# A change to a kernel

A Trainium2 kernel in raw Bass. Each change is traced through the code before it is run; then its result is given, and at the end why.

## The inputs

From the reference program:

~~~python
kernel_name = 'mk_cond_resid_d4_seqx_r4_86da14'
~~~

The reference program's inputs, by name, type and shape:

~~~text
x: float32 [64, 64, 512]
itok_B_1_198: int32 [64]
itok_B_0_3: int32 [64]
itok_Bx257_0_4111: int32 [64, 257]
itok_B_37_3939: int32 [64]
itok_B_0_6: int32 [64]
L0_cond_weights: float32 [200, 64, 64]
L1_cond_W_base: float32 [512, 512]
L1_cond_Wt: float32 [512, 512]
L1_cond_A: float32 [4, 16, 512]
L1_cond_B_w: float32 [4, 512, 16]
L1_cond_Wp: float32 [512, 512]
L1_cond_scaling: float32 [4]
L2_cond_Wq: float32 [512, 512]
L2_cond_Wk: float32 [256, 512]
L2_cond_Wv: float32 [256, 512]
L2_cond_Wo: float32 [512, 512]
L2_cond_q_norm_scale: float32 [64]
L2_cond_k_norm_scale: float32 [64]
L2_cond_k_blocks: float32 [4112, 4, 16, 64]
L2_cond_v_blocks: float32 [4112, 4, 16, 64]
L3_cond_W: float32 [512, 512]
L3_cond_A: float32 [8, 16, 512]
L3_cond_Bm: float32 [8, 512, 16]
L3_cond_scalings: float32 [8]
~~~

## The kernel

This version passes the check below. Parts that the changes do not touch are left out, as marked.

~~~python
from contextlib import ExitStack
import numpy as np
import concourse.bass as bass
from concourse import mybir
F32, F32R, I32 = mybir.dt.float32, mybir.dt.float32r, mybir.dt.int32
ALU, ACT, AX = mybir.AluOpType, mybir.ActivationFunctionType, mybir.AxisListType
B, T, D = 64, 64, 512
PAIRS = B // 2
KC = D // 128
H, G, HD = 8, 4, 64
NBLK, BLOCK, WINDOW = 257, 16, 256
NCACHE = 16 * NBLK
MAXPOS = NBLK * BLOCK
CONDS = 200
R = 16
E1, E3 = 4, 8
WR = T // BLOCK + 1
RD = 21
NE = WR * B
JQ = RD * 4
OQ = BLOCK // 4
ROW = OQ * G * HD
NPOS = RD * BLOCK
SKIP = float(1 << 20)
MASKED = 1e30
KEY = 1024
EPS = 1e-6
SCALE = 256.0 ** -0.5
def program(nc, t):
    with ExitStack() as whole:
        pk = nc.dram_tensor("patched_k", (NE * 4, ROW), F32).ap()
        pv = nc.dram_tensor("patched_v", (NE * 4, ROW), F32).ap()
        q_dram = nc.dram_tensor("q_rows", (PAIRS, 128, H * HD), F32).ap()
        x2_dram = nc.dram_tensor("x2_t", (PAIRS, 128, KC * 128), F32).ap()
        def keep(name, shape, dt=F32):
            return whole.enter_context(nc.sbuf_tensor(name, shape, dt))
# ... lines 37 to 48 left out
        with ExitStack() as early:
            def early_t(name, shape, dt=F32):
                return early.enter_context(nc.sbuf_tensor(name, shape, dt))
# ... lines 52 to 65 left out
def prepare(nc, ctx, t, s, w, pk, pv):
    def sb(name, shape, dt=F32):
        return ctx.enter_context(nc.sbuf_tensor(f"prep_{name}", shape, dt))
    def sem(name):
        return ctx.enter_context(nc.semaphore(f"prep_{name}"))
# ... lines 71 to 74 left out
    cols = sb("cols", [128, 4])
# ... lines 76 to 88 left out
    first = sb("first", [128, RD + WR])
# ... lines 90 to 99 left out
    ps = [ctx.enter_context(nc.psum_tensor(f"prep_ps{i}", [128, 512], F32)) for i in range(4)]
# ... lines 101 to 103 left out
    step, pe_step, dist_ready = sem("step"), sem("pe_step"), sem("dist_ready")
# ... lines 105 to 115 left out
            def link(ins, mark=None):
                n[0] += 1
                ins.then_inc(step, 1)
                dve.wait_ge(step, n[0])
                if mark:
                    marks[mark] = n[0]
# ... lines 122 to 208 left out
            link(v.tensor_scalar(s["half"][:], frow[:, 7, :], 0.25, None, ALU.add))
            link(v.tensor_scalar(s["mask1"][:], frow[:, 2, :], cols[:, 1:2], sc1[:, 0:1], ALU.is_equal, ALU.mult))
            link(v.tensor_scalar(s["mask3"][:], frow[:, 3, :], cols[:, 2:3], sc3[:, 0:1], ALU.is_equal, ALU.mult))
# ... lines 212 to 234 left out
        def _(sp):
            for dst, name in smalls:
                sp.dma_start(dst[:], t[name]).then_inc(small_in, 16)
            sp.dma_start(later[:], t["later"]).then_inc(later_in, 16)
            for dst, name in ((wt, "wt"), (at, "at"), (bt, "bt"), (wpt, "wpt")):
                sp.dma_start(dst[:], t[name]).then_inc(lora_in, 16)
            for dst, name in ((s["wo"], "wot"), (s["a3"], "a3t"), (s["b3"], "b3"), (w["normscale"], "normscale")):
                sp.dma_start(dst[:], t[name]).then_inc(keep_in, 16)
            sp.wait_ge(keep_in, 64)
            for n in range(2 * WR * 2):
                table_out = (pk, pv)[n % 2].rearrange("(j b q) f -> j q b f", j=WR, q=4)
                j, half = divmod(n // 2, 2)
                sp.wait_ge(blk_in[n % 4], 16 * (n // 4) + 16)
                for q2 in range(2):
                    sp.dma_start(table_out[j, 2 * half + q2], blkbuf[n % 4][64 * q2:64 * q2 + 64, :])\
                        .then_inc(blk_out[n % 4], 16)
            for i in range(4):
                sp.wait_ge(blk_out[i], 32 * 5)
        @block.scalar
        def _(act):
            for n, (name, h, _, _) in enumerate(split_w[0:2]):
                act.dma_start(stage[n][:], t[name]).then_inc(stage_in[n], 16)
            act.wait_ge(step, marks["keyed"])
            for j in range(RD + WR):
                nc.scalar.activation(dist[:, j, :], key[:], ACT.Abs, bias=keyed[:, j:j + 1]).then_inc(dist_ready, 1)
            for n, (name, h, _, _) in enumerate(split_w):
                if n < 2:
                    continue
                act.wait_ge(stage_free, n - 1)
                act.dma_start(stage[n % 2][:], t[name]).then_inc(stage_in[n % 2], 16)
        @block.gpsimd
        def _(pool):
            pool.wait_ge(step, marks["init_idx"])
            for n in range(2 * WR * 2):
                j, half = divmod(n // 2, 2)
                if n >= 4:
                    pool.wait_ge(blk_out[n % 4], 32 * (n // 4))
                src = t["k_rows"] if n % 2 == 0 else t["v_rows"]
                pool.indirect_dma_start(blkbuf[n % 4][:], None, src,
                                        bass.IndirectOffsetOnAxis(ap=init_idx[:, j, half:half + 1], axis=0),
                                        bounds_check=NCACHE * 4 - 1, oob_is_err=False).then_inc(blk_in[n % 4], 16)
        @block.tensor
        def _(pe):
            pe.wait_ge(lora_in, 64)
            for m in range(KC):
                for k in range(KC):
                    mm = pe.matmul(ps[0][:, m * 64:m * 64 + 64], wt[:, k, m * 128:m * 128 + 128], at[:, k, :],
                                   start=(k == 0), stop=(k == KC - 1))
            mm.then_inc(pe_step, 1)
            for d in range(2):
                for k in range(KC):
                    mm = pe.matmul(ps[1][64 * d:64 * d + 64, :], bt[:, k, :], wpt[:, k, :],
                                   start=(k == 0), stop=(k == KC - 1))
            mm.then_inc(pe_step, 1)
            pe.wait_ge(step, marks["diag"])
            for j in range(WR):
                mm = pe.matmul(ps[2][:, j * B:j * B + B], ones[:, :], diag[:, j, :], start=True, stop=True)
            mm.then_inc(pe_step, 1)
            pe.wait_ge(step, marks["over"])
            for j in range(WR):
                for j2 in range(WR):
                    mm = pe.matmul(ps[3][0:B, j * BLOCK:j * BLOCK + BLOCK], over[:, j2, j * B:j * B + B],
                                   valid[:, j2, :], start=(j2 == 0), stop=(j2 == WR - 1))
            mm.then_inc(pe_step, 1)
            pe.wait_ge(step, marks["quarter"])
            for c in range(2):
                mm = pe.transpose(ps[2][0:JQ, c * B:c * B + B], quarter[:, c, :], s["ident"][0:B, 0:B])
            mm.then_inc(pe_step, 1)
            pe.wait_ge(step, marks["move"])
            pe.transpose(ps[3][:, 128:128 + B], move[:].rearrange("b a t -> b (a t)"),
                         s["ident"][0:B, 0:B]).then_inc(pe_step, 1)
def project(nc, ctx, t, s, w, pk, pv, q_dram, x2_dram):
    GP = 4
    TURNS = PAIRS // GP
    N = GP * 128
    def sb(name, shape, dt=F32):
        return ctx.enter_context(nc.sbuf_tensor(f"proj_{name}", shape, dt))
    def sem(name):
        return ctx.enter_context(nc.semaphore(f"proj_{name}"))
# ... lines 314 to 322 left out
    NH = H + G
    sq, y, t1, t2 = (sb(n, [128, NH, HD]) for n in ("sq", "y", "t1", "t2"))
    ss, ms, rs = (sb(n, [128, NH]) for n in ("ss", "ms", "rs"))
    q_out = [sb(f"q_out{i}", [128, H, HD]) for i in range(2)]
    kv_out = [sb(f"kv_out{p}", [128, 2, G, HD]) for p in range(GP)]
    x1_ps = [ctx.enter_context(nc.psum_tensor(f"x1_ps{i}", [128, KC, 128], F32)) for i in range(2)]
    x2_ps = [ctx.enter_context(nc.psum_tensor(f"x2_ps{i}", [128, N], F32)) for i in range(3)]
    z_ps = ctx.enter_context(nc.psum_tensor("z_ps", [128, N], F32))
    q_bank = ctx.enter_context(nc.psum_tensor("q_bank", [128, N], F32))
    kv_bank = ctx.enter_context(nc.psum_tensor("kv_bank", [128, N], F32))
# ... lines 333 to 349 left out
    def turns(engine, body):
        body(0, 2)
        with engine.Fori(1, TURNS - 2) as i:
            body(i, 2)
        body(TURNS - 2, 1)
        body(TURNS - 1, 0)
    def wait(engine, semaphore, value):
        if not isinstance(value, int) or value > 0:
            engine.wait_ge(semaphore, value)
    def some(x, n=1):
        return slice(x, x + n) if isinstance(x, int) else bass.ds(x, n)
    with nc.Block() as block:
        @block.sync
        def _(sp):
            def load(n, p, before):
                wait(sp, x1_mm, before)
                sp.dma_start(xn[p][:], t["x_pairs"][some(n)].rearrange("a p n -> p (a n)")).then_inc(x_in[p], 16)
            def body(i, follow):
                if follow:
                    for p in range(GP):
                        load(GP * i + GP + p, p, GP * i + p + 1)
                sp.wait_ge(x2_raw, KC * i + KC)
                for p in range(GP):
                    sp.dma_start(x2_dram[some(GP * i + p)].rearrange("a p (k n) -> p (a k) n", k=KC),
                                 x2r[:, :, p * 128:p * 128 + 128]).then_inc(x2_stored, 16)
                for p in range(GP):
                    sp.wait_ge(turned, GP * i + p + 1)
                    sp.dma_start(q_dram[some(GP * i + p)].rearrange("a p n -> p (a n)"),
                                 q_out[p % 2][:].rearrange("p h d -> p (h d)")).then_inc(q_stored[p % 2], 16)
            for p in range(GP):
                load(p, p, 0)
            turns(sp, body)
            sp.wait_ge(x2_stored, 16 * PAIRS)
            for i in range(2):
                sp.wait_ge(q_stored[i], 16 * PAIRS // 2)
        @block.gpsimd
        def _(pool):
            def columns(c, i):
                for p in range(GP):
                    wait(pool, (cw_in, rope_in, kv_scattered)[c][p], (32 if c == 2 else 16) * i)
                pool.sem_inc(begun, 1)
                pool.tensor_copy(idx[c][:], s["pair_idx"][:, some(GP * i, GP), c]).then_inc(idx_ready[c], 1)
                pool.wait_ge(idx_ready[c], i + 1)
            def weights(n, p):
                wait(pool, mix_ready, n - GP + 1)
                pool.sem_inc(begun, 1)
                pool.indirect_dma_start(cw[p][:], None, t["l0w"],
                                        bass.IndirectOffsetOnAxis(ap=idx[0][:, p:p + 1], axis=0),
                                        bounds_check=CONDS * T - 1, oob_is_err=False).then_inc(cw_in[p], 16)
            def angles(n, p):
                wait(pool, turn_ready, n - GP + 1)
                pool.sem_inc(begun, 1)
                pool.indirect_dma_start(rope[p][:].rearrange("p a d -> p (a d)"), None, t["rope"],
                                        bass.IndirectOffsetOnAxis(ap=idx[1][:, p:p + 1], axis=0),
                                        bounds_check=MAXPOS - 1, oob_is_err=False).then_inc(rope_in[p], 16)
            def body(i, follow):
                columns(2, i)
                if follow > 0:
                    columns(1, i + 1)
                if follow > 1:
                    columns(0, i + 2)
                for p in range(GP):
                    n = GP * i + p
                    pool.wait_ge(turned, n + 1)
                    pool.wait_ge(squared, n + 1)
                    pool.sem_inc(begun, 1)
                    for kv in range(2):
                        pool.indirect_dma_start(positions[kv],
                                                bass.IndirectOffsetOnAxis(ap=idx[2][:, p:p + 1], axis=0),
                                                kv_out[p][:, kv].rearrange("p g d -> p (g d)"), None,
                                                bounds_check=NE * BLOCK - 1, oob_is_err=False)\
                            .then_inc(kv_scattered[p], 16)
                    if follow > 0:
                        angles(n + GP, p)
                    if follow > 1:
                        weights(n + 2 * GP, p)
            for p in range(GP):
                pool.memset(mix[p][:], 0.0).then_inc(mix_zero, 1)
            columns(0, 0)
            for p in range(GP):
                weights(p, p)
            columns(1, 0)
            for p in range(GP):
                angles(p, p)
            columns(0, 1)
            for p in range(GP):
                weights(GP + p, p)
            turns(pool, body)
            for p in range(GP):
                pool.wait_ge(kv_scattered[p], 32 * TURNS)
# ... lines 440 to 460 left out
            def lora(o):
                oc = slice(o * 128, o * 128 + 128)
                pe.matmul(x2_at[o][:], w["pbh"][:, oc], zs[:], start=False, stop=False)
                pe.matmul(x2_at[o][:], w["pbl"][:, oc], zs[:], start=False, stop=True).then_inc(x2_mm, 1)
            def body(i, follow):
                pe.wait_ge(x1_low, GP * i + GP)
                wait(pe, z_masked, i)
                for k in range(KC):
                    for m, (wa, xa) in enumerate((("awh", x1h), ("awh", x1l), ("awl", x1h))):
                        mm = pe.matmul(z_ps[:], w[wa][:, k, :], xa[:, k, :],
                                       start=(k == 0 and m == 0), stop=(k == KC - 1 and m == 2))
                mm.then_inc(z_mm, 1)
                base(i, 0)
                base(i, 1)
                base(i, 2)
                pe.wait_ge(z_low, i + 1)
                lora(0)
                lora(1)
                base(i, 3)
                lora(2)
                lora(3)
                if follow:
                    mix_tokens(i + 1, GP * i + GP, 0)
                for p in range(GP):
                    n = GP * i + p
                    if follow and p < GP - 1:
                        mix_tokens(i + 1, n + GP + 1, p + 1)
                    if p == 0:
                        pe.wait_ge(x2_low, KC * i + KC)
                    wait(pe, scaled, n - 1)
                    wait(pe, squared, n - 1)
                    tok = slice(p * 128, p * 128 + 128)
                    for out, wh, wl in ((q_ps[p % 2].rearrange("p a b -> p (a b)"), "wqh", "wql"),
                                        (kv_ps[p % 2].rearrange("p a b c -> p (a b c)"), "wkvh", "wkvl")):
                        for k in range(KC):
                            for m, (xa, wa) in enumerate(((x2h, wh), (x2l, wh), (x2h, wl))):
                                mm = pe.matmul(out, xa[:, k, tok], w[wa][:, k, :],
                                               start=(k == 0 and m == 0), stop=(k == KC - 1 and m == 2))
                    mm.then_inc(qkv_mm, 1)
# ... lines 500 to 503 left out
        def _(act):
            sc = nc.scalar
            def x1_part(n, p):
                act.wait_ge(x1_mm, n + 1)
                sc.copy(x1h[:, :, p * 128:p * 128 + 128], x1_ps[p % 2][:]).then_inc(x1_high, 1)
            def body(i, follow):
                act.wait_ge(z_masked, i + 1)
                sc.copy(zs[:], zm[:]).then_inc(z_high, 1)
                for o in range(KC):
                    act.wait_ge(x2_mm, KC * i + o + 1)
                    if o == 0:
                        wait(act, x2_stored, 16 * GP * i)
                    sc.copy(x2r[:, o, :], x2_at[o][:]).then_inc(x2_raw, 1)
                    sc.copy(x2h[:, o, :], x2_at[o][:]).then_inc(x2_high, 1)
                if follow:
                    x1_part(GP * i + GP, 0)
                for p in range(GP):
                    if follow and p < GP - 1:
                        x1_part(GP * i + GP + p + 1, p + 1)
                    act.wait_ge(qkv_mm, GP * i + p + 1)
                    wait(act, scaled, GP * i + p)
                    sc.activation(sq[:, 0:H, :], q_ps[p % 2], ACT.Square)
                    sc.activation(sq[:, H:NH, :], kv_ps[p % 2][:, 0], ACT.Square)
                    wait(act, kv_scattered[p], 32 * i)
                    sc.copy(kv_out[p][:, 1], kv_ps[p % 2][:, 1]).then_inc(squared, 1)
                    act.wait_ge(averaged, GP * i + p + 1)
                    sc.activation(rs[:], ms[:], ACT.Sqrt).then_inc(rooted, 1)
            for p in range(GP):
                x1_part(p, p)
            turns(act, body)
        @block.vector
        def _(dve):
            v = nc.vector
            def mixer(i, n, p):
                dve.wait_ge(cw_in[p], 16 * i + 16)
                wait(dve, x1_mm, n - GP + 1)
                for r in (slice(0, 64), slice(64, 128)):
                    ins = v.tensor_tensor(mix[p][r, r], cw[p][r, :], s["ident"][r, r], ALU.add)
                ins.then_inc(mix_ready, 1)
            def x1_rest(n, p):
                dve.wait_ge(x1_high, n + 1)
                tok = slice(p * 128, p * 128 + 128)
                v.tensor_tensor(x1l[:, :, tok], x1_ps[p % 2][:], x1h[:, :, tok].bitcast(F32), ALU.subtract)\
                    .then_inc(x1_low, 1)
            def norm_and_turn(i, n, p):
# ... lines 549 to 564 left out
                for k, (a, b) in enumerate(((0, H), (H, NH))):
# ... lines 566 to 568 left out
                    for u in range(2):
                        ins = v.tensor_tensor(t2[:, a:b, u * hh:u * hh + hh], y[:, a:b, hh - u * hh:HD - u * hh],
                                              turn[:, k, 1, u * hh:u * hh + hh].unsqueeze(1)
                                              .broadcast_to([128, m, hh]), ALU.mult)
                ins.then_inc(chain, 1)
                dve.wait_ge(chain, 3 * n + 3)
                wait(dve, q_stored[p % 2], 16 * (2 * i + p // 2))
# ... lines 576 to 578 left out
            def body(i, follow):
                dve.wait_ge(z_mm, i + 1)
                v.tensor_tensor(zm[:].rearrange("p (b t) -> p b t", t=T), z_ps[:].rearrange("p (b t) -> p b t", t=T),
                                s["mask1"][:, some(2 * GP * i, 2 * GP)].unsqueeze(2).broadcast_to([128, 2 * GP, T]),
                                ALU.mult).then_inc(z_masked, 1)
                dve.wait_ge(z_high, i + 1)
                v.tensor_tensor(zs[64:128, :], zm[64:128, :], zs[64:128, :].bitcast(F32), ALU.subtract)\
                    .then_inc(z_low, 1)
                if follow:
                    for p in range(GP):
                        mixer(i + 1, GP * i + GP + p, p)
                for o in range(KC):
                    dve.wait_ge(x2_high, KC * i + o + 1)
                    v.tensor_tensor(x2l[:, o, :], x2r[:, o, :], x2h[:, o, :].bitcast(F32), ALU.subtract)\
                        .then_inc(x2_low, 1)
                if follow:
                    x1_rest(GP * i + GP, 0)
                for p in range(GP):
                    if follow and p < GP - 1:
                        x1_rest(GP * i + GP + p + 1, p + 1)
                    norm_and_turn(i, GP * i + p, p)
# ... lines 600 to 605 left out
def attend(nc, ctx, t, s, pk, pv, q_dram, x2_dram):
    QUAD = 4
    def sb(name, shape, dt=F32):
        return ctx.enter_context(nc.sbuf_tensor(f"attn_{name}", shape, dt))
    def sem(name):
        return ctx.enter_context(nc.semaphore(f"attn_{name}"))
# ... lines 612 to 625 left out
    x3, x3h, x3l = sb("x3", [128, KC, 128]), sb("x3h", [128, KC, 128], F32R), sb("x3l", [128, KC, 128], F32R)
    z3 = sb("z3", [128, 128])
    outs = [sb(f"outs{i}", [128, D]) for i in range(2)]
    def pb(name):
        return ctx.enter_context(nc.psum_tensor(name, [128, 512], F32))
    kt_ps, s_ps, pt_ps = ([pb(f"{n}{i}") for i in range(2)] for n in ("kt_ps", "s_ps", "pt_ps"))
    o_ps, m_ps = pb("o_ps"), pb("m_ps")
    begun = sem("begun")
    idx_ready = sem("idx_ready")
    k_base, k_in = [sem(f"k_base{i}") for i in range(2)], [sem(f"k_in{i}") for i in range(2)]
    v_base, v_in = [sem(f"v_base{i}") for i in range(QUAD)], [sem(f"v_in{i}") for i in range(QUAD)]
    q_in, x2_in = [sem(f"q_in{i}") for i in range(2)], [sem(f"x2_in{i}") for i in range(2)]
    keys_high, keys_split, keys_mm, keys_out = (sem(n) for n in ("keys_high", "keys_split", "keys_mm", "keys_out"))
    q_high, q_split, q_mm, q_out = (sem(n) for n in ("q_high", "q_split", "q_mm", "q_out"))
# ... lines 640 to 643 left out
    values_mm, o_out = sem("values_mm"), sem("o_out")
    wo_mm, x3_sum, x3_high, x3_low = sem("wo_mm"), sem("x3_sum"), sem("x3_high"), sem("x3_low")
    z3_mm, z3_out, l3_mm, out_ready = sem("z3_mm"), sem("z3_out"), sem("l3_mm"), sem("out_ready")
    out_stored = [sem(f"out_stored{i}") for i in range(2)]
    QUADS = B // QUAD
    def quads(engine, body):
        body(0, True, False)
        with engine.Fori(1, QUADS - 1) as i:
            body(i, False, False)
        body(QUADS - 1, False, True)
    def wait(engine, semaphore, value):
        if not isinstance(value, int) or value > 0:
            engine.wait_ge(semaphore, value)
    def one(x):
        return slice(x, x + 1) if isinstance(x, int) else bass.ds(x, 1)
    with nc.Block() as block:
        @block.sync
        def _(sp):
            def load_q(pair, u, uses):
                wait(sp, q_split, uses)
                sp.dma_start(qn[u][:], q_dram[one(pair)].rearrange("a p n -> p (a n)")).then_inc(q_in[u], 16)
            def store(pair, u):
                sp.wait_ge(out_ready, pair + 1)
                sp.dma_start(t["out_pairs"][one(pair)].rearrange("a p n -> p (a n)"), outs[u][:])\
                    .then_inc(out_stored[u], 16)
            def body(i, first, last):
                for u in range(2):
                    pair = 2 * i + u
                    if not (last and u == 1):
                        load_q(pair + 1, (u + 1) % 2, pair)
                    wait(sp, x3_sum, pair - 1)
                    sp.dma_start(x2[u][:].rearrange("p k n -> p (k n)"),
                                 x2_dram[one(pair)].rearrange("a p n -> p (a n)")).then_inc(x2_in[u], 16)
                    if not first:
                        store(pair - 2, u)
            load_q(0, 0, 0)
            quads(sp, body)
            for u in range(2):
                store(PAIRS - 2 + u, u)
            for u in range(2):
                sp.wait_ge(out_stored[u], 16 * PAIRS // 2)
        @block.gpsimd
        def _(pool):
            def gather(dst, table, col, bound, done):
                pool.sem_inc(begun, 1)
                pool.indirect_dma_start(dst[:].rearrange("p o g d -> p (o g d)"), None, table, bass.IndirectOffsetOnAxis(ap=col, axis=0),
                                        bounds_check=bound, oob_is_err=False).then_inc(done, 16)
            def columns(row, r, turns):
                wait(pool, v_in[r], 16 * turns)
                pool.sem_inc(begun, 1)
                pool.tensor_copy(ridx[r][:], s["row_idx"][:, one(row), :].rearrange("p a k -> p (a k)"))\
                    .then_inc(idx_ready, 1)
                pool.wait_ge(idx_ready, row + 1)
            def keys(row, r):
                wait(pool, keys_split, G * (row - 1))
                gather(kt[r % 2], t["k_rows"], ridx[r][:, 0:1], NCACHE * 4 - 1, k_base[r % 2])
            def keys_written(row, r, uses):
                pool.wait_ge(k_base[r % 2], 16 * uses)
                gather(kt[r % 2], pk, ridx[r][:, 1:2], NE * 4 - 1, k_in[r % 2])
            def values(row, r):
                wait(pool, values_mm, 2 * (row - 3))
                gather(vt[r], t["v_rows"], ridx[r][:, 0:1], NCACHE * 4 - 1, v_base[r])
            def values_written(r, turns):
                pool.wait_ge(v_base[r], 16 * turns)
                gather(vt[r], pv, ridx[r][:, 1:2], NE * 4 - 1, v_in[r])
            def body(i, first, last):
                for r in range(QUAD):
                    b = QUAD * i + r
                    n, m = (r + 1) % QUAD, (r + 2) % QUAD
                    if not (last and r >= QUAD - 2):
                        columns(b + 2, m, i + (r + 2) // QUAD)
                        keys(b + 2, m)
                    if not (last and r == QUAD - 1):
                        values(b + 1, n)
                    if not (last and r >= QUAD - 2):
                        keys_written(b + 2, m, 2 * i + (r + 2) // 2 + 1)
                    if not (last and r == QUAD - 1):
                        values_written(n, i + 1 + (r + 1) // QUAD)
            for r in range(2):
                columns(r, r, 0)
                keys(r, r)
                keys_written(r, r, 1)
            values(0, 0)
            values_written(0, 1)
            quads(pool, body)
        @block.tensor
        def _(pe):
            def turn_probs(b, r, g):
                pe.wait_ge(normed, G * (b - 1) + g + 1)
                wait(pe, probs_out[g % 2], 2 * (b - 1) + g // 2)
                for o in range(4):
                    mm = pe.transpose(pt_ps[g % 2][0:JQ, o * 128:o * 128 + 128],
                                      prob[(r - 1) % 2][:, g, o * JQ:o * JQ + JQ], s["ident"][:])
                mm.then_inc(probs_mm, 1)
            def scores(b, r, g, pair):
                pe.wait_ge(keys_out, G * b + g + 1)
                if g == 0 and r % 2 == 0:
                    pe.wait_ge(q_out, 4 * pair + 4)
                wait(pe, masked, G * b + g - 1)
                for m in range(2):
                    mm = pe.matmul(s_ps[g % 2][:, 0:NPOS],
                                   qs[r // 2][:, m, r % 2, 2 * g:2 * g + 2, :].rearrange("p h t -> p (h t)"),
                                   ks[r % 2][:, g, :], start=(m == 0), stop=(m == 1))
                mm.then_inc(scores_mm, 1)
            def turn_keys(n, g):
                pe.wait_ge(keys_split, G * n + g + 1)
                wait(pe, keys_out, G * n + g - 1)
                for o in range(OQ):
                    mm = pe.transpose(kt_ps[g % 2][:, o * JQ:o * JQ + JQ],
                                      kd[:, g, o].rearrange("p a d -> p (a d)").bitcast(F32), s["ident"][0:JQ, 0:JQ])
                mm.then_inc(keys_mm, 1)
            def turn_q(pair, u, step):
                if step == 0:
                    pe.wait_ge(q_split, pair + 1)
                elif step == 3:
                    wait(pe, out_ready, pair - 1)
                wait(pe, q_out, 4 * pair + step)
                for hh in range(4):
                    window = qd[:, 4 * (step // 2) + hh].rearrange("p a d -> p (a d)")
                    at = HD * (step % 2)
                    mm = pe.transpose(m_ps[:, hh * 128:hh * 128 + 128], window[:, at:at + 128].bitcast(F32),
                                      s["ident"][:])
                mm.then_inc(q_mm, 1)
            def values(b, r, i, c, pair):
                for j in range(2):
                    pe.wait_ge(probs_out[j], 2 * (b - 1) + c + 1)
                if c == 0:
                    pe.wait_ge(v_in[(r - 1) % QUAD], 16 * (i + (r > 0)))
                    if r % 2 == 1:
                        wait(pe, o_out, pair)
                at = ((r - 1) % 2) * 256 + c * 128
                for o in range(4):
                    for g2 in range(2):
                        mm = pe.matmul(o_ps[64 * g2:64 * g2 + 64, at:at + 128],
                                       vt[(r - 1) % QUAD][:, o, 2 * c + g2, :],
                                       pt[2 * c + g2][:, o, :], start=(o == 0), stop=(o == 3))
                mm.then_inc(values_mm, 1)
            def wo(pair):
                pe.wait_ge(o_out, pair)
                wait(pe, out_ready, pair - 1)
                pe.wait_ge(q_out, min(4 * pair + 7, 4 * PAIRS) if isinstance(pair, int) else 4 * pair + 7)
                for m in range(KC):
                    for k in range(KC):
                        mm = pe.matmul(m_ps[:, m * 128:m * 128 + 128], s["wo"][:, k, m * 128:m * 128 + 128],
                                       ot[:, :, k, :], start=(k == 0), stop=(k == KC - 1))
                mm.then_inc(wo_mm, 1)
            def lora3(pair):
                pe.wait_ge(x3_sum, pair)
                for k in range(KC):
                    mm = pe.matmul(m_ps[:, 0:128], s["a3"][:, k, :], x3[:, k, :], start=(k == 0), stop=(k == KC - 1))
                mm.then_inc(z3_mm, 1)
            def out3(pair):
                pe.wait_ge(z3_out, pair)
                pe.wait_ge(x3_low, pair)
                for k in range(KC):
                    for m, (xa, wa) in enumerate(((x3h, "w3h"), (x3l, "w3h"), (x3h, "w3l"))):
                        pe.matmul(m_ps[:], xa[:, k, :], s[wa][:, k, :], start=(k == 0 and m == 0), stop=False)
                pe.matmul(m_ps[:], z3[:], s["b3"][:], start=False, stop=True).then_inc(l3_mm, 1)
            def body(i, first, last):
                for r in range(QUAD):
                    b, pair, u = QUAD * i + r, 2 * i + r // 2, r // 2
                    before, after = not (first and r == 0), not (last and r == QUAD - 1)
                    for g in range(G):
                        if before:
                            turn_probs(b, r, g)
                        scores(b, r, g, pair)
                        if after:
                            turn_keys(b + 1, g)
                        if not (last and u == 1) and (r % 2 == 0 and g > 0 or r % 2 == 1 and g == 3):
                            turn_q(pair + 1, (u + 1) % 2, g - 1 if r % 2 == 0 else 3)
                        if r % 2 == 1 and not (first and u == 0) and g < 3:
                            (wo, lora3, out3)[g](pair)
                        if before and g >= 2:
                            values(b, r, i, g - 2, pair)
            for g in range(G):
                turn_keys(0, g)
            for step in range(4):
                turn_q(0, 0, step)
            quads(pe, body)
            for g in range(G):
                turn_probs(B, 0, g)
                if g >= 2:
                    values(B, 0, QUADS, g - 2, PAIRS)
            wo(PAIRS)
            lora3(PAIRS)
            out3(PAIRS)
        @block.scalar
        def _(act):
            sc = nc.scalar
            def probs_copy(b, g):
                act.wait_ge(probs_mm, G * (b - 1) + g + 1)
                wait(act, values_mm, 2 * (b - 1))
                sc.copy(pt[g][:].rearrange("p o c -> p (o c)"), pt_ps[1][0:JQ, :]).then_inc(probs_out[1], 1)
            def mask_distance(row, r):
                wait(act, masked, G * (row - 1))
                sc.activation(mask[r % 2][:], s["pcol"][:], ACT.Abs, bias=s["centre"][:, one(row)])\
                    .then_inc(distances, 1)
            def exponents(b, r, g):
                act.wait_ge(masked, G * b + g + 1)
                p = prob[r % 2][:, g, :]
                sc.activation(p, p, ACT.Exp, bias=low[:, r % 2, g:g + 1], scale=-1.0,
                              accum_out=rsum[:, r % 2, g:g + 1]).then_inc(exped, 1)
            def keys_part(n, rn, g, uses):
                if g == 0:
                    act.wait_ge(k_in[rn % 2], 16 * uses)
                wait(act, keys_mm, G * (n - 1) + g + 1)
                sc.copy(kd[:, g, :, 0], kt[rn % 2][:, :, g]).then_inc(keys_high, 1)
            def keys_copy(n, rn, g):
                act.wait_ge(keys_mm, G * n + g + 1)
                sc.copy(ks[rn % 2][:, g, :], kt_ps[g % 2][:, 0:NPOS]).then_inc(keys_out, 1)
            def q_part(pair, u, uses):
                act.wait_ge(q_in[u], 16 * uses)
                wait(act, q_mm, 4 * pair)
                sc.copy(qd[:, :, 0:3:2, :].rearrange("p h a d -> p a h d"),
                        qn[u][:].rearrange("p (h d) -> p h d", h=H).unsqueeze(1).broadcast_to([128, 2, H, HD]))\
                    .then_inc(q_high, 1)
            def o_copy(pair):
                act.wait_ge(values_mm, 4 * pair)
                wait(act, wo_mm, pair - 1)
                sc.copy(ot[:].rearrange("p b k t -> p (b k t)"), o_ps[:]).then_inc(o_out, 1)
            def x3_copy(pair):
                act.wait_ge(x3_sum, pair)
                wait(act, l3_mm, pair - 1)
                sc.copy(x3h[:], x3[:]).then_inc(x3_high, 1)
            def out_copy(pair, u, uses):
                act.wait_ge(l3_mm, pair)
                wait(act, out_stored[u], 16 * uses)
                sc.copy(outs[u][:], m_ps[:]).then_inc(out_ready, 1)
            def body(i, first, last):
                for r in range(QUAD):
                    b, pair, u = QUAD * i + r, 2 * i + r // 2, r // 2
                    before, after = not (first and r == 0), not (last and r == QUAD - 1)
                    tail = r % 2 == 1 and not (first and u == 0)
                    for g in range(G):
                        if tail and g == 0:
                            o_copy(pair)
                        if before and g % 2 == 1:
                            probs_copy(b, g)
                        exponents(b, r, g)
                        if after:
                            keys_copy(b + 1, r + 1, g)
                        if g < 3 and after:
                            keys_part(b + 1, r + 1, g + 1, 0)
                        elif g == 3 and not (last and r >= QUAD - 2):
                            keys_part(b + 2, r + 2, 0, 2 * i + (r + 2) // 2 + 1)
                        if r % 2 == 0 and g == 0 and not (last and u == 1):
                            q_part(pair + 1, (u + 1) % 2, i + 1 + u)
                        if tail and g == 0:
                            x3_copy(pair)
                        if after and g == 1:
                            mask_distance(b + 1, r + 1)
                        if tail and g == 2:
                            out_copy(pair, (u + 1) % 2, i + u - 1)
            mask_distance(0, 0)
            for g in range(G):
                keys_part(0, 0, g, 1)
            q_part(0, 0, 1)
            for g in range(G):
                keys_copy(0, 0, g)
            keys_part(1, 1, 0, 1)
            quads(act, body)
            for g in (1, 3):
                probs_copy(B, g)
            o_copy(PAIRS)
            x3_copy(PAIRS)
            out_copy(PAIRS, 1, QUADS - 1)
        @block.vector
        def _(dve):
            v = nc.vector
            def mask_far(row, r):
                dve.wait_ge(distances, row + 1)
                v.tensor_scalar(mask[r % 2][:], mask[r % 2][:], s["half"][:, one(row)], MASKED,
                                ALU.is_gt, ALU.mult).then_inc(mask_step, 1)
            def probs_copy(b, g):
                dve.wait_ge(probs_mm, G * (b - 1) + g + 1)
                wait(dve, values_mm, 2 * (b - 1))
                v.tensor_copy(pt[g][:].rearrange("p o c -> p (o c)"), pt_ps[0][0:JQ, :]).then_inc(probs_out[0], 1)
            def inverse(n, r, g):
                dve.wait_ge(exped, n)
                v.reciprocal(rinv[:, r % 2, g:g + 1], rsum[:, r % 2, g:g + 1]).then_inc(summed, 1)
            def lowest(r, g):
                v.tensor_tensor_reduce(prob[r % 2][:, g, :], s_ps[g % 2][:, 0:NPOS], mask[r % 2][:], 1.0, 3e38,
                                       ALU.add, ALU.min, low[:, r % 2, g:g + 1]).then_inc(masked, 1)
            def normalise(n, r, g):
                dve.wait_ge(summed, n)
                p = prob[r % 2][:, g, :]
                v.tensor_scalar(p, p, rinv[:, r % 2, g:g + 1], None, ALU.mult).then_inc(normed, 1)
            def keys_rest(n, rn, g):
                dve.wait_ge(keys_high, G * n + g + 1)
                v.tensor_tensor(kd[:, g, :, 1], kt[rn % 2][:, :, g], kd[:, g, :, 0].bitcast(F32), ALU.subtract)\
                    .then_inc(keys_split, 1)
            def q_rest(pair, u):
                dve.wait_ge(q_high, pair + 1)
                v.tensor_tensor(qd[:, :, 1, :], qn[u][:].rearrange("p (h d) -> p h d", h=H),
                                qd[:, :, 0, :].bitcast(F32), ALU.subtract).then_inc(q_split, 1)
            def q_copy(pair, u, step):
                dve.wait_ge(q_mm, 4 * pair + step + 1)
                h = 4 * (step // 2)
                v.tensor_copy(qs[u][:, step % 2, :, h:h + 4, :],
                              m_ps[:].rearrange("p (h b t) -> p b h t", h=4, b=2)).then_inc(q_out, 1)
            def x3_add(pair, u, uses):
                dve.wait_ge(wo_mm, pair)
                dve.wait_ge(x2_in[u], 16 * uses)
                v.tensor_tensor(x3[:], m_ps[:].rearrange("p (k n) -> p k n", k=KC), x2[u][:], ALU.add)\
                    .then_inc(x3_sum, 1)
            def x3_rest(pair):
                dve.wait_ge(x3_high, pair)
                v.tensor_tensor(x3l[:], x3[:], x3h[:].bitcast(F32), ALU.subtract).then_inc(x3_low, 1)
            def z3_mask(pair):
                dve.wait_ge(z3_mm, pair)
                cols = slice(2 * pair - 2, 2 * pair) if isinstance(pair, int) else bass.ds(2 * pair - 2, 2)
                v.tensor_tensor(z3[:].rearrange("p (b t) -> p b t", b=2),
                                m_ps[:, 0:128].rearrange("p (b t) -> p b t", b=2),
                                s["mask3"][:, cols].unsqueeze(2).broadcast_to([128, 2, T]), ALU.mult)\
                    .then_inc(z3_out, 1)
            def body(i, first, last):
                for r in range(QUAD):
                    b, pair, u = QUAD * i + r, 2 * i + r // 2, r // 2
                    before, after = not (first and r == 0), not (last and r == QUAD - 1)
                    tail = r % 2 == 1 and not (first and u == 0)
                    for g in range(G):
                        if before and g % 2 == 0:
                            probs_copy(b, g)
                        prev = (G * b + g, r, g - 1) if g > 0 else (G * b, r - 1, G - 1)
                        dve.wait_ge(scores_mm, G * b + g + 1)
                        if g == 0:
                            dve.wait_ge(mask_step, b + 1)
                        if g > 0 or before:
                            inverse(*prev)
                        lowest(r, g)
                        if g > 0 or before:
                            normalise(*prev)
                        if g < 3 and after:
                            keys_rest(b + 1, r + 1, g + 1)
                        elif g == 3 and not (last and r >= QUAD - 2):
                            keys_rest(b + 2, r + 2, 0)
                        if not (last and u == 1):
                            if r % 2 == 0 and g == 0:
                                q_rest(pair + 1, (u + 1) % 2)
                            elif r % 2 == 0 or g == 3:
                                q_copy(pair + 1, (u + 1) % 2, g - 1 if r % 2 == 0 else 3)
                        if tail and g == 0:
                            x3_add(pair, (u + 1) % 2, i + u)
                        if tail and g == 1:
                            x3_rest(pair)
                            z3_mask(pair)
                        if after and g == 3:
                            mask_far(b + 1, r + 1)
            mask_far(0, 0)
            for g in range(G):
                keys_rest(0, 0, g)
            q_rest(0, 0)
            keys_rest(1, 1, 0)
            for step in range(4):
                q_copy(0, 0, step)
            quads(dve, body)
            inverse(G * B, QUAD - 1, G - 1)
            normalise(G * B, QUAD - 1, G - 1)
            for g in (0, 2):
                probs_copy(B, g)
            x3_add(PAIRS, 1, QUADS)
            x3_rest(PAIRS)
            z3_mask(PAIRS)
def kernel(**inputs):
    import concourse.bacc as bacc
    from concourse.bass_utils import run_bass_kernel_spmd
    a = {k: np.asarray(v) for k, v in inputs.items()}
    def chunks(m):
        return m.reshape(KC, 128, m.shape[1]).transpose(1, 0, 2)
    def quarters(m):
        return m.transpose(0, 2, 1, 3).reshape(NCACHE * 4, ROW)
    def rows(m):
        return np.broadcast_to(m, (128,) + m.shape)
# ... lines 1017 to 1026 left out
    laid = {
# ... lines 1028 to 1044 left out
        "sc1": np.tile(np.repeat(a["L1_cond_scaling"], R), 2)[:, None],
# ... lines 1046 to 1055 left out
    for name, m in laid.items():
        arrays[f"in_{name}"] = np.ascontiguousarray(m)
        t[name] = nc.dram_tensor(f"in_{name}", m.shape, mybir.dt.from_np(m.dtype), kind="ExternalInput").ap()
    t["out_pairs"] = nc.dram_tensor("out", (PAIRS, 128, D), F32, kind="ExternalOutput").ap()
# ... lines 1060 to 1063 left out
~~~

## The check

Each version is built for the chip and then run in the instruction-level simulator with its race detector on. The run must end, and the outputs must be finite and agree with the reference within bounds. A version can fail by a data race, a semaphore race, a deadlock, NaN or inf, wrong values, a read of memory that it has not written, or a refusal by the build. The simulator fills memory that was never written with NaN and refuses most reads of bytes that still belong to an earlier tile.

## Change 1, to the kernel above

~~~diff
--- before.py
+++ after.py
@@ -630,6 +630,7 @@
         return ctx.enter_context(nc.psum_tensor(name, [128, 512], F32))
     kt_ps, s_ps, pt_ps = ([pb(f"{n}{i}") for i in range(2)] for n in ("kt_ps", "s_ps", "pt_ps"))
     o_ps, m_ps = pb("o_ps"), pb("m_ps")
+    z_ps = kt_ps[1][:, 384:512]
     begun = sem("begun")
     idx_ready = sem("idx_ready")
     k_base, k_in = [sem(f"k_base{i}") for i in range(2)], [sem(f"k_in{i}") for i in range(2)]
@@ -681,7 +682,7 @@
             for u in range(2):
                 store(PAIRS - 2 + u, u)
             for u in range(2):
-                sp.wait_ge(out_stored[u], 16 * PAIRS // 2)
+                sp.wait_ge(out_stored[u], 16 * PAIRS // 2 + 16)
         @block.gpsimd
         def _(pool):
             def gather(dst, table, col, bound, done):
@@ -755,8 +756,9 @@
             def turn_q(pair, u, step):
                 if step == 0:
                     pe.wait_ge(q_split, pair + 1)
-                elif step == 3:
-                    wait(pe, out_ready, pair - 1)
+                    wait(pe, out_ready, pair - 2)
+                elif step == 2:
+                    wait(pe, x3_sum, pair - 1)
                 wait(pe, q_out, 4 * pair + step)
                 for hh in range(4):
                     window = qd[:, 4 * (step // 2) + hh].rearrange("p a d -> p (a d)")
@@ -778,41 +780,54 @@
                                        vt[(r - 1) % QUAD][:, o, 2 * c + g2, :],
                                        pt[2 * c + g2][:, o, :], start=(o == 0), stop=(o == 3))
                 mm.then_inc(values_mm, 1)
-            def wo(pair):
-                pe.wait_ge(o_out, pair)
-                wait(pe, out_ready, pair - 1)
-                pe.wait_ge(q_out, min(4 * pair + 7, 4 * PAIRS) if isinstance(pair, int) else 4 * pair + 7)
-                for m in range(KC):
+            def wo(pair, half):
+                if half == 0:
+                    pe.wait_ge(o_out, pair)
+                    wait(pe, out_ready, pair - 1)
+                    pe.wait_ge(q_out, min(4 * pair + 6, 4 * PAIRS) if isinstance(pair, int) else 4 * pair + 6)
+                for m in (2 * half, 2 * half + 1):
                     for k in range(KC):
                         mm = pe.matmul(m_ps[:, m * 128:m * 128 + 128], s["wo"][:, k, m * 128:m * 128 + 128],
                                        ot[:, :, k, :], start=(k == 0), stop=(k == KC - 1))
-                mm.then_inc(wo_mm, 1)
+                if half == 1:
+                    mm.then_inc(wo_mm, 1)
             def lora3(pair):
                 pe.wait_ge(x3_sum, pair)
+                pe.wait_ge(keys_out, min(8 * pair + 10, G * B) if isinstance(pair, int) else 8 * pair + 10)
+                wait(pe, z3_out, pair - 1)
                 for k in range(KC):
-                    mm = pe.matmul(m_ps[:, 0:128], s["a3"][:, k, :], x3[:, k, :], start=(k == 0), stop=(k == KC - 1))
+                    mm = pe.matmul(z_ps, s["a3"][:, k, :], x3[:, k, :], start=(k == 0), stop=(k == KC - 1))
                 mm.then_inc(z3_mm, 1)
-            def out3(pair):
-                pe.wait_ge(z3_out, pair)
-                pe.wait_ge(x3_low, pair)
-                for k in range(KC):
+            def out3(pair, half):
+                if half == 0:
+                    pe.wait_ge(x3_low, pair)
+                    pe.wait_ge(x3_sum, pair)
+                    pe.wait_ge(q_out, min(4 * pair + 8, 4 * PAIRS) if isinstance(pair, int) else 4 * pair + 8)
+                for k in (2 * half, 2 * half + 1):
                     for m, (xa, wa) in enumerate(((x3h, "w3h"), (x3l, "w3h"), (x3h, "w3l"))):
                         pe.matmul(m_ps[:], xa[:, k, :], s[wa][:, k, :], start=(k == 0 and m == 0), stop=False)
-                pe.matmul(m_ps[:], z3[:], s["b3"][:], start=False, stop=True).then_inc(l3_mm, 1)
+                if half == 1:
+                    pe.wait_ge(z3_out, pair)
+                    pe.matmul(m_ps[:], z3[:], s["b3"][:], start=False, stop=True).then_inc(l3_mm, 1)
             def body(i, first, last):
                 for r in range(QUAD):
                     b, pair, u = QUAD * i + r, 2 * i + r // 2, r // 2
                     before, after = not (first and r == 0), not (last and r == QUAD - 1)
+                    tail = r % 2 == 1 and not (first and u == 0)
                     for g in range(G):
+                        scores(b, r, g, pair)
                         if before:
                             turn_probs(b, r, g)
-                        scores(b, r, g, pair)
+                        if tail and g == 3:
+                            lora3(pair)
                         if after:
                             turn_keys(b + 1, g)
-                        if not (last and u == 1) and (r % 2 == 0 and g > 0 or r % 2 == 1 and g == 3):
-                            turn_q(pair + 1, (u + 1) % 2, g - 1 if r % 2 == 0 else 3)
-                        if r % 2 == 1 and not (first and u == 0) and g < 3:
-                            (wo, lora3, out3)[g](pair)
+                        if r % 2 == 0 and not first and g < 2:
+                            out3(pair - 1, g)
+                        if tail and g < 2:
+                            wo(pair, g)
+                        if g >= 2 and not (last and u == 1):
+                            turn_q(pair + 1, (u + 1) % 2, 2 * (r % 2) + g - 2)
                         if before and g >= 2:
                             values(b, r, i, g - 2, pair)
             for g in range(G):
@@ -822,11 +837,15 @@
             quads(pe, body)
             for g in range(G):
                 turn_probs(B, 0, g)
-                if g >= 2:
+                if g < 2:
+                    out3(PAIRS - 1, g)
+                else:
                     values(B, 0, QUADS, g - 2, PAIRS)
-            wo(PAIRS)
+            for half in range(2):
+                wo(PAIRS, half)
             lora3(PAIRS)
-            out3(PAIRS)
+            for half in range(2):
+                out3(PAIRS, half)
         @block.scalar
         def _(act):
             sc = nc.scalar
@@ -865,9 +884,15 @@
                 act.wait_ge(x3_sum, pair)
                 wait(act, l3_mm, pair - 1)
                 sc.copy(x3h[:], x3[:]).then_inc(x3_high, 1)
+            def z3_mask(pair):
+                act.wait_ge(z3_mm, pair)
+                for u in range(2):
+                    col = 2 * pair - 2 + u
+                    ins = sc.mul(z3[:, T * u:T * u + T], z_ps[:, T * u:T * u + T], s["mask3"][:, one(col)])
+                ins.then_inc(z3_out, 1)
             def out_copy(pair, u, uses):
                 act.wait_ge(l3_mm, pair)
-                wait(act, out_stored[u], 16 * uses)
+                act.wait_ge(out_stored[u], 16 * uses + 16)
                 sc.copy(outs[u][:], m_ps[:]).then_inc(out_ready, 1)
             def body(i, first, last):
                 for r in range(QUAD):
@@ -877,35 +902,42 @@
                     for g in range(G):
                         if tail and g == 0:
                             o_copy(pair)
+                        if r % 2 == 0 and not first and g == 2:
+                            out_copy(pair - 1, u, i - 1)
+                        exponents(b, r, g)
                         if before and g % 2 == 1:
                             probs_copy(b, g)
-                        exponents(b, r, g)
+                        if tail and g == 3:
+                            z3_mask(pair)
                         if after:
                             keys_copy(b + 1, r + 1, g)
-                        if g < 3 and after:
-                            keys_part(b + 1, r + 1, g + 1, 0)
-                        elif g == 3 and not (last and r >= QUAD - 2):
-                            keys_part(b + 2, r + 2, 0, 2 * i + (r + 2) // 2 + 1)
+                        if g == 0 and after:
+                            keys_part(b + 1, r + 1, 3, 0)
+                        elif g > 0 and not (last and r >= QUAD - 2):
+                            keys_part(b + 2, r + 2, g - 1, 2 * i + (r + 2) // 2 + 1)
                         if r % 2 == 0 and g == 0 and not (last and u == 1):
                             q_part(pair + 1, (u + 1) % 2, i + 1 + u)
-                        if tail and g == 0:
-                            x3_copy(pair)
                         if after and g == 1:
                             mask_distance(b + 1, r + 1)
                         if tail and g == 2:
-                            out_copy(pair, (u + 1) % 2, i + u - 1)
+                            x3_copy(pair)
+            for i in range(2):
+                act.sem_inc(out_stored[i], 16)
             mask_distance(0, 0)
             for g in range(G):
                 keys_part(0, 0, g, 1)
             q_part(0, 0, 1)
             for g in range(G):
                 keys_copy(0, 0, g)
-            keys_part(1, 1, 0, 1)
+            for g in range(3):
+                keys_part(1, 1, g, 1)
             quads(act, body)
-            for g in (1, 3):
-                probs_copy(B, g)
+            probs_copy(B, 1)
+            out_copy(PAIRS - 1, 0, QUADS - 1)
+            probs_copy(B, 3)
             o_copy(PAIRS)
             x3_copy(PAIRS)
+            z3_mask(PAIRS)
             out_copy(PAIRS, 1, QUADS - 1)
         @block.vector
         def _(dve):
@@ -949,13 +981,6 @@
             def x3_rest(pair):
                 dve.wait_ge(x3_high, pair)
                 v.tensor_tensor(x3l[:], x3[:], x3h[:].bitcast(F32), ALU.subtract).then_inc(x3_low, 1)
-            def z3_mask(pair):
-                dve.wait_ge(z3_mm, pair)
-                cols = slice(2 * pair - 2, 2 * pair) if isinstance(pair, int) else bass.ds(2 * pair - 2, 2)
-                v.tensor_tensor(z3[:].rearrange("p (b t) -> p b t", b=2),
-                                m_ps[:, 0:128].rearrange("p (b t) -> p b t", b=2),
-                                s["mask3"][:, cols].unsqueeze(2).broadcast_to([128, 2, T]), ALU.mult)\
-                    .then_inc(z3_out, 1)
             def body(i, first, last):
                 for r in range(QUAD):
                     b, pair, u = QUAD * i + r, 2 * i + r // 2, r // 2
@@ -973,27 +998,27 @@
                         lowest(r, g)
                         if g > 0 or before:
                             normalise(*prev)
-                        if g < 3 and after:
-                            keys_rest(b + 1, r + 1, g + 1)
-                        elif g == 3 and not (last and r >= QUAD - 2):
-                            keys_rest(b + 2, r + 2, 0)
+                        if g < 2 and after:
+                            keys_rest(b + 1, r + 1, g + 2)
+                        elif g >= 2 and not (last and r >= QUAD - 2):
+                            keys_rest(b + 2, r + 2, g - 2)
                         if not (last and u == 1):
-                            if r % 2 == 0 and g == 0:
+                            if r % 2 == 0 and g == 1:
                                 q_rest(pair + 1, (u + 1) % 2)
-                            elif r % 2 == 0 or g == 3:
-                                q_copy(pair + 1, (u + 1) % 2, g - 1 if r % 2 == 0 else 3)
-                        if tail and g == 0:
+                            elif g >= 2:
+                                q_copy(pair + 1, (u + 1) % 2, 2 * (r % 2) + g - 2)
+                        if tail and g == 1:
                             x3_add(pair, (u + 1) % 2, i + u)
-                        if tail and g == 1:
+                        if tail and g == 3:
                             x3_rest(pair)
-                            z3_mask(pair)
                         if after and g == 3:
                             mask_far(b + 1, r + 1)
             mask_far(0, 0)
             for g in range(G):
                 keys_rest(0, 0, g)
             q_rest(0, 0)
-            keys_rest(1, 1, 0)
+            for g in range(2):
+                keys_rest(1, 1, g)
             for step in range(4):
                 q_copy(0, 0, step)
             quads(dve, body)
@@ -1003,7 +1028,6 @@
                 probs_copy(B, g)
             x3_add(PAIRS, 1, QUADS)
             x3_rest(PAIRS)
-            z3_mask(PAIRS)
 def kernel(**inputs):
     import concourse.bacc as bacc
     from concourse.bass_utils import run_bass_kernel_spmd
~~~

### Trace

1. Hunks, all in `attend`.
- `z_ps = kt_ps[1][:, 384:512]`: a new view inside the bank of `kt_ps[1]`.
- SP's final `out_stored` wait rises from 256 to 272.
- `turn_q`: step 0 waits `out_ready >= pair-2`, step 2 waits `x3_sum >= pair-1`.
- `wo` and `out3` are split in halves. `lora3` writes `z_ps` and waits `keys_out >= 8*pair+10` and `z3_out >= pair-1`.
- PE body and epilogue are reordered; `out3` is delayed.
- `z3_mask` moves from DVE to ACT (`sc.mul` reading `z_ps`).
- `out_copy` waits `16*uses+16`; ACT adds `sem_inc(out_stored[i], 16)`.
- ACT and DVE bodies shift `keys_part`, `keys_rest`, `q_rest`, `q_copy`, `x3_add`, `x3_copy`, `x3_rest`.

2. Shapes. `NPOS = 21*16 = 336`, so key transposes fill columns 0:336 of `kt_ps[1]` and `z_ps` at 384:512 is disjoint in bytes but in the same 2 KiB bank. No new allocation. `sc.mul` takes a PSUM input and a `[128,1]` SBUF column, both legal for ScalarE.

3. Numbering of pairs. `wo(pair)` waits `o_out >= pair`, and tail runs at rows b = 2*pair+1 for pair >= 1; the argument p handles data pair p-1. Tail calls cover p = 1..31, the epilogue p = 32. PE calls `out3(pair-1, g)` at even r when `not first`: i=1, r=0 has pair=2, giving `out3(1)`; r=2 gives `out3(2)`. At i=15: `out3(29)`, `out3(30)`; epilogue `out3(31)`, `out3(32)`. In i=0, r=3 runs tail(1), at row 3; `out3(1)` follows at row 4 (pair=2). That fits "next even row". At i=1, r=1 is row 5, pair=2, tail(2); r=2 is row 6, pair=3, so `out3(pair-1)` is `out3(2)`. Consistent. At i=15: row 60 has pair=30, `out3(29)`; row 62 has pair=31, `out3(30)`; row 63 is tail(31). All 32 calls exist once.

4. `out_stored` counts. `out_copy(pair-1, u, i-1)` at even r: `out_copy(p)` with p = pair-1 writes data pair p-1 = pair-2 into `outs[u]`, u = pair%2; SP's `store(pair-2, u)` reads `outs[u]` after `out_ready >= pair-1`. Slots match. At i=1 the wait is 16, met by the `sem_inc`; at i=2 it is 32, the seed plus the i=1 store. Epilogue `out_copy(31, 0, 15)` waits 256: seed plus 15 stores in i=1..15. Final total is 16+256 = 272, as SP waits. Can different increments meet a wait? The seed is on ACT's own queue before every `out_copy`, and each store needs the preceding `out_copy`, so one store is in flight per slot at most. Closed.

5. The bank of `kt_ps[1]`, PE writing `z_ps` against ACT `keys_copy`. `lora3(p)` sits at row b=2p+1, g=3, before `turn_keys(b+1, 3)`. The last key write to `kt_ps[1]` was `turn_keys(b+1, 1)`; its copy makes `keys_out = 4(b+1)+2 = 8p+10`. For p=1: 18, matching the wait. For p=31: `min(258, 256) = 256`, all copies. Closed.

6. The same bank, ACT reading `z_ps` against PE writing keys. PE order at tail, g=3: `lora3(pair)`, whose last matmul raises `z3_mm`, then `turn_keys(b+1, 3)`, which writes `kt_ps[3 % 2] = kt_ps[1][:, o*JQ:o*JQ+JQ]`. Its waits are `keys_split >= 4(b+1)+4` and `keys_out >= 4(b+1)+2`. ACT order at g=3: `exponents`, `probs_copy`, `z3_mask(pair)` (waits only `z3_mm >= pair`), `keys_copy(b+1, r+1, 3)`. Question: does anything order `z3_mask`'s read with those transposes?
- `keys_out >= 8p+10` was already required by `lora3`; it comes from ACT's g=1 step.
- `keys_split >= 4(b+1)+4` comes from DVE `keys_rest(b+1, r+1, 3)`, now issued at g=1, which waits on ACT's `keys_part(b+1, r+1, 3, 0)` at g=0. Both precede `z3_mask`.
- `turn_keys` has no wait on `z3_out`, and `z3_mask` has no wait on `keys_mm`.
First instance: i=0, r=3, b=3, p=1: `lora3(1)` raises `z3_mm` to 1, PE goes on to `turn_keys(4, 3)` with waits 20 and 18 already met, while ACT's `z3_mask(1)` is released by the same increment. All 128 partitions are involved on both sides. The Trainium skill, page "PSUM — Partial Sum Buffer", states that a TensorE write and a ScalarE read on one bank and quadrant collide even at disjoint columns, and that PSUM must be guarded by bank, not by address. These two accesses are unordered: a bank conflict. The data of `z_ps` itself survives, since `first_mm` clears bits only.

7. Does a deadlock come earlier? Keys: ACT order per row is (b+1,3), (b+2,0), (b+2,1), (b+2,2); the prologue ends at (1,2), so `keys_high` counts in order. DVE order is (b+1,2), (b+1,3), (b+2,0), (b+2,1), after prologue (1,1). `keys_part(b+2, g-1)` at ACT step g waits `keys_mm >= 4(b+1)+g`, from `turn_keys(b+1, g-1)`, an earlier PE step; that also protects `kd[:, g-1]`. `keys_part(b+2, 0)` at g=1 waits `k_in` for row b+2, whose gather waits `keys_split >= 4(b+1)`, from row b-1, g=1. In the ACT prologue `keys_part(1,1,g)` waits `keys_mm >= g+1`, from PE's prologue. No cycle.

8. `m_ps` sequence. Even row: `out3(pair-1)` at g=0,1, `turn_q(pair+1)` steps 0,1 at g=2,3. Odd row: `wo` at g=0,1, steps 2,3 at g=2,3.
- Step 0 waits `out_ready >= (pair+1)-2`, the `out_copy(pair-1)` ACT issues first at g=2; it needs `l3_mm` from PE's g=1. Closed.
- `wo` half 0 waits `q_out >= 4pair+6`, steps 0,1 of pair+1 copied.
- Step 2 waits `x3_sum >= pair`, from `x3_add` at DVE g=1.
- `out3(p, 0)` waits `q_out >= 4p+8`, all four copies.
The open `out3` group spans two g steps; between them only other banks get `start=True`. In the epilogue `wo(32, 0)` waits `out_ready >= 31`, given by `out_copy(31)` before `o_copy(32)`.

9. `x3`, `z3` reuse. `x3_add(p)` follows `wo(p)`, which waits `out_ready >= p-1`, hence after `out3(p-1)`, `lora3(p-1)` and `x3_rest(p-1)`. `x3_copy(p)` waits `l3_mm >= p-1`; `x3_rest(p)` follows it. `z3_mask(p)` comes after `out_copy(p-1)`'s `l3_mm` wait on ACT, so `z3` is free. `lora3(p)` waits `z3_out >= p-1`. `out3(p,0)` waits `x3_low >= p`, from DVE g=3 of the tail row, which needs ACT's `x3_copy` at g=2. No cycle.

10. `scores` before `turn_probs`. `scores(b,g)` waits `masked >= 4b+g-1` and `keys_out >= 4b+g+1`, both from earlier steps; at even rows `q_out >= 4pair+4` comes from the previous row's g=3 copy, which needs only that row's PE work. `lowest(r,g)` overwrites `prob[r%2]`, last read by `turn_probs(b-1, g)`, a row earlier than `scores(b,g)` in matmul order. DVE's `probs_copy(b,0)` precedes `lowest`, and waits `probs_mm` from `turn_probs(b,0)`, which needs `normed >= 4(b-1)+1` and `probs_out` of the prior row; PE reaches it after `scores(b,0)` without needing DVE's row b. `turn_probs(b,2)` needs only row b-1 normalisations, the last made at DVE g=0. Closed. `qn` reload: `load_q` waits `q_split`, unchanged in count.

11. Weighing. Counts, slots and waits hold and no cycle appears. The one fault is step 6: the ScalarE read of `z_ps` and the transposes of `turn_keys(b+1, 3)` share a bank with nothing ordering them, from row 3 on, on every tail but the last. The bytes are disjoint, so a detector that tracks only bytes or needs overlap in time could let it through; by the bank rule the version is expected to fail with a PSUM bank conflict.

Verdict before the run: it fails with a data race (chance of passing: 27 in 100).

### Result

The version failed with a data race.

~~~text
PsumBankConflict: PSUM bank conflict (core 0): Activation READ(kt_ps1) and the earlier PE WRITE(kt_ps1) both use PSUM bank 1, partitions 0-31, and nothing orders them: the earlier instruction is PE instruction #1761 and engine Activation is only synchronized with PE instructions through #1757.
Prior Instruction I-3790 :  PE Matmult out=[dt.float32@kt_ps1_set+252:[[512, 128], [1, 84]]] in=[dt.float32@ident_set:[[128, 84], [1, 84]], dt.float32@attn_kd_set+1920:[[2048, 84], [1, 128]]] start_tensor_calc=True stop_tensor_calc=True is_transpose=True tile_size=(128, 128) tile_position=(0, 0)  update:S[attn_keys_mm]++1
Current Instruction I-5142 : ACT Activation wait:S[attn_z3_mm]>=1 out=[dt.float32@attn_z3_set:[[128, 128], [1, 64]]] in=[dt.float32@kt_ps1_set+384:[[512, 128], [1, 64]], 0, dt.float32@mask3_set:[[64, 128], [1, 1]], 0] func=ActivationFunctionType.Identity 
~~~

## Trying a fix

Step 6 of the trace found this fault. The ACT read waiting `attn_z3_mm >= 1` is `z3_mask(1)`, ordered only through PE #1757; PE #1761, at `kt_ps1` column 252 = 3*84, is the last transpose of `turn_keys(4, 3)`. PE must wait for `z3_out` between `lora3` and those transposes.

~~~diff
--- before.py
+++ after.py
@@ -821,4 +821,5 @@
                         if tail and g == 3:
                             lora3(pair)
+                            pe.wait_ge(z3_out, pair)
                         if after:
                             turn_keys(b + 1, g)
~~~

The wait puts both ScalarE reads of `z_ps` before the next write to that bank, on every tail. The risk is a cycle, but ACT reaches `z3_mask` after `exponents(b, r, 3)` and `probs_copy(b, 3)`, which need only `scores(b, r, 3, pair)` and `turn_probs(b, r, 3)`, both issued earlier on PE. The epilogue writes no more keys. What remains is a later fault, hidden so far, around the seeded `out_stored` or the split `out3`; their counts look sound. Chance of passing: 87 in 100.

The patched version passed the check.

The run confirms that the `z3_out` wait orders the `z3_mask` reads before the next key transposes; the patched version was not run on a chip. It cures the fault and gives up the overlap of those reads with `turn_keys(b + 1, 3)`. The last tail waits too, though no key transposes follow. In the forecast, "which need only" is false: `exponents` waits on `masked`, from DVE's `lowest`, and `probs_copy` also on `values_mm`. Both are met by work that does not depend on anything PE issues after the new wait, so no cycle arises.

## Why change 1 failed

The rule is in the message and in the Trainium skill, "PSUM — Partial Sum Buffer": two engines on one bank and quadrant must be ordered, even at disjoint columns. The original read `m_ps[:, 0:128]`, and `out3` waited on `z3_out` before writing there. By that page, an overlap on a chip raises `PSUM_COLLISION` and mostly gives the reader wrong data (not run).

The trace in hindsight. Step 6 decided the case and holds. One sentence of step 10 is too strong: `turn_probs(b,2)` needs more than row b-1's normalisations, since it also waits on `probs_out[0] >= 2 * (b - 1) + 1`, which `probs_copy(b, 0)` raises at DVE g=0 of row b. That copy needs only earlier PE steps, so the step still closes. The result settles the doubt in step 11: the checker flags unordered use of a bank although columns 0:336 and 384:512 are disjoint. The patched version differs from the failing one by one wait, and the simulator found no further fault in the counts and reuse that steps 4, 5 and 7 to 10 argue. Step 2 did not say that the allocation of `mask3` is left out; the removed `broadcast_to([128, 2, T])` implies its 128 partitions, and the message confirms a 128-partition, one-element column. Steps 7 and 10 used `kd`, `prob` and `qn`, whose allocations are also left out.

To carry over. When a change places a new view in spare columns of a PSUM bank already in use, check each access to the view against every access by another engine to the same bank and quadrant, including TensorE writes issued just after the view's own matmul. A wait on the view's producer alone does not order those later writes.
